# A change to a kernel

A Trainium2 kernel in raw Bass. Each change is traced through the code before it is run; then its result is given, and at the end why.

## The inputs

From the reference program:

~~~python
kernel_name = 'mk_hybrid_d1_jaxref_r8_64d692'
~~~

The reference program's inputs, by name, type and shape:

~~~text
L0_attn_a_x: float32 [16, 256, 128]
L0_attn_a_wq: float32 [128, 128]
L0_attn_a_bq: float32 [128]
L0_attn_a_wk: float32 [128, 128]
L0_attn_a_bk: float32 [128]
L0_attn_a_wv: float32 [128, 128]
L0_attn_a_bv: float32 [128]
L0_attn_a_wo: float32 [128, 128]
L0_attn_a_bo: float32 [128]
L0_attn_b_W_qkv: float32 [128, 384]
L0_attn_b_b_qkv: float32 [384]
L0_attn_b_W_proj: float32 [128, 128]
L0_attn_b_b_proj: float32 [128]
L0_ffn_Wr: float32 [128, 8]
L0_ffn_Wg: float32 [8, 128, 512]
L0_ffn_Wu: float32 [8, 128, 512]
L0_ffn_Wd: float32 [8, 512, 128]
~~~

## The kernel

This version passes the check below. Parts that the changes do not touch are left out, as marked.

~~~python
from contextlib import ExitStack
import concourse.bass as bass
from concourse import mybir
F32 = mybir.dt.float32
BF16 = mybir.dt.bfloat16
I32 = mybir.dt.int32
ALU = mybir.AluOpType
ACT = mybir.ActivationFunctionType
AX_X = mybir.AxisListType.X
P = 128
B, T, D = 16, 256, 128
H, HD = 16, 8
NBLK = B * T // P
TERMS = 6
ROWS = TERMS * HD
E, HID = 8, 512
HB = HID // P
G = 2
GBLK = NBLK // G
NT = 2 * GBLK + E - 1
CST_DESC, CST_TILE, CST_HEAD, CST_TRIU = 0, E, E + NT, E + NT + P
CST_COLS = CST_TRIU + P
TILES = G * NT
# ... lines 24 to 26 left out
PCH = 23
POS = [8 * (h // 8) + 4 * (h % 2) + (h % 8) // 2 for h in range(H)]
RING = 3
RSQRT_MAGIC = float(0x5F3759DF)
def after(eng, sem, value):
    if isinstance(value, int) and value <= 0:
        return
    eng.wait_ge(sem, value)
class Layer:
    pass
def build(nc, A, out):
    with ExitStack() as ctx:
# ... lines 39 to 49 left out
        psM = psum("psM")
# ... lines 51 to 53 left out
        mean_rstd = sb("mean_rstd", [P, NBLK, 2])
        bn6 = sb("bn6", [P, NBLK, 6])
        nwt = sb("nwt", [P, 3, NBLK])
        ident = sb("ident", [P, P])
# ... lines 58 to 60 left out
        xs = sb("xs", [P, 2, D])
        xT = [sb(f"xT{r}", [P, T]) for r in range(RING)]
        qk = sb("qk", [P, 2, T])
        rest = sb("rest", [P, 2, T])
        part = sb("part", [P, 2, 3, T], BF16)
        qst = [sb(f"qst{r}", [P, 8, T], BF16) for r in range(RING)]
        kst = [sb(f"kst{r}", [P, 8, T], BF16) for r in range(RING)]
# ... lines 68 to 76 left out
        head_ones = cst[:, CST_HEAD:CST_HEAD + P]
        absq = sb("absq", [P, T])
        junk = sb("junk", [P, 3, T])
        st = sb("st", [P, 4])
        row = sb("row", [1, 56])
        prow = sb("prow", [1, 8, H])
        half = sb("half", [1, 2, H])
# ... lines 84 to 93 left out
        zero = sb("zero", [P, D])
# ... lines 95 to 120 left out
        scr_part = dram("scr_part", (2, P, TERMS, T), BF16)
# ... lines 122 to 132 left out
        s_mset = sem("s_mset")
        s_cst = sem("s_cst")
        s_half = sem("s_half")
        s_lnB = sem("s_lnB")
# ... lines 137 to 142 left out
        r_gat = [[sem(f"R_gat{g}{q}") for q in range(4)] for g in range(G)]
        f_sem = {n: sem("F_" + n) for n in ["T_ps", "xT", "wg", "wu", "g", "u", "silu", "h", "y_ps", "y"]}
# ... lines 145 to 168 left out
        LB = layer("B", False)
# ... lines 170 to 172 left out
        def pe_setup(pe, L):
            s = L.s
            pe.wait_ge(s["wp"], 4)
            pe.wait_ge(s_const_dve, 2)
            for o in range(2):
# ... lines 178 to 183 stand in the diff
            rP, rS, rT, rO = c % 3, (c - 2) % 3, (c - 3) % 3, (c - 4) % 3
            cols = kcols(L)
# ... lines 186 to 218 left out
            for h in range(H):
# ... lines 220 to 265 left out
                if h == 1 and S_ and not L.causal:
# ... lines 267 to 269 left out
                    nc.tensor.matmul(psM[:, 0:2 * H], ones_row[0:1, 0:P],
                                     prow[0:1, 0:2, :].rearrange("p a h -> p (a h)"),
                                     start=True, stop=True, skip_group_check=True)
                    for u in range(2):
                        last = nc.tensor.matmul(psM[0:8, 2 * H + u:2 * H + u + 1],
                                                prow[0:1, 2, 8 * u:8 * u + 8], ones_row[0:1, 0:1],
# ... lines 276 to 298 stand in the diff
                    after(pe, s["m2"], 2 * bS + 1)
                    if P_:
                        after(pe, s["qk"], 2 * (j + 1))
                    else:
                        after(pe, s["qk"], 2 * B)
                    after(pe, s["v"], bS)
                    for k in range(2):
                        last = nc.tensor.matmul(psM[:, k * P:(k + 1) * P], xT[rS][:, k * P:(k + 1) * P],
# ... lines 307 to 323 stand in the diff
                        after(pe, s["m2"], 2 * (bT + 1))
# ... lines 325 to 347 left out
        def act_setup(act, L):
# ... lines 349 to 354 stand in the diff
            rP = c % 3
            cols = kcols(L)
            def split_copy(i):
# ... lines 358 to 360 left out
                src = qk if i == 0 else rest
                nc.scalar.activation(part[:, :, i, :], src[:], ACT.Copy).then_inc(s["split"], 1)
# ... lines 363 to 376 left out
            def evac_onT(qb):
                after(act, s["onT_ps"], 2 * bO + qb + 1)
                after(act, s["y"], 2 * bO + qb)
                nc.scalar.activation(onT[:], psN[:, 0:P], ACT.Copy).then_inc(s["onT"], 1)
            for h in range(H):
                if h == 1 and T_:
                    high_max(bT, 1, (c - 3) % 3)
# ... lines 384 to 400 stand in the diff
                    high_max(bS, 0, (c - 2) % 3)
# ... lines 402 to 405 left out
                if T_:
# ... lines 407 to 409 left out
                    if L.causal:
                        nc.scalar.activation(pT[:, g % 8, 0:cols], psT[g % 2][:, 0:cols], ACT.Exp,
                                             scale=float(HD) ** -0.5).then_inc(s["exp"], 1)
                    else:
                        i = POS[g]
                        r = (c - 3) % 3
                        nc.scalar.activation(pT[:, g % 8, 0:cols], psT[g % 2][:, 0:cols], ACT.Exp,
                                             scale=scb[r][:, 0, i:i + 1],
                                             bias=scb[r][:, 1, i:i + 1]).then_inc(s["exp"], 1)
# ... lines 419 to 436 stand in the diff
            s = L.s
            dve.wait_ge(s["w"], 16 * 4)
            for o in range(2):
                nc.vector.tensor_copy(L.w_perm[:, o, :].rearrange("p (a t i) -> p a t i", a=2, t=8),
# ... lines 441 to 446 stand in the diff
            rS = (c - 2) % 3
            C_ = not L.causal and 0 <= j - 1 < B
# ... lines 449 to 475 left out
            for h in range(H):
# ... lines 477 to 482 left out
                if S_:
# ... lines 484 to 486 left out
                    if h % 8 == 0:
                        if L.causal:
                            after(dve, s["mxu"], 2 * bS + u - 1)
                        else:
                            after(dve, s["mT"], 2 * bS + u - 1)
                    n = 3 if L.causal else 2
                    nc.vector.tensor_reduce(mx3[:, u, 0:n, pos:pos + 1].rearrange("p a b -> p (a b)"),
# ... lines 494 to 507 stand in the diff
                    normalise(0)
# ... lines 509 to 520 stand in the diff
                    after(dve, s["exp"], 16 * (j - 5) + 16)
                    nc.vector.tensor_copy(scb[r][:].rearrange("p a h -> p (a h)"),
# ... lines 523 to 543 stand in the diff
                    low_max(bS, 0, (c - 2) % 3)
                if h == 13 and V_:
                    after(dve, s["v_ps"], bS + 1)
                    after(dve, s["PV"], 4 * (bS - 2))
                    for k in range(2):
                        ins = nc.vector.tensor_tensor(
                            out=vp[rS][:, k, :, 0:HD], in0=psM[:, k * P:(k + 1) * P].rearrange("p (h c) -> p h c", c=HD),
                            in1=L.b_wide[:, 0, :].rearrange("p (h c) -> p h c", c=HD), op=ALU.add)
                    ins.then_inc(s["v"], 1)
                if h == 12 and O_:
                    normalise(1)
                if h == 14 and P_ and L.causal:
                    split_rest(1)
                if h == 15 and O_:
# ... lines 558 to 563 stand in the diff
            if L.pool_hook:
                L.pool_hook(pool, j, 0)
# ... lines 566 to 609 stand in the diff
                for h in range(H):
                    after(pool, s["exp"], 16 * bT + h + 1)
                    d = pT[:, (h ^ 1) % 8, 0:384].rearrange("p (a k) -> p a k", a=3)[:, 0:3:2, :]
                    nc.gpsimd.affine_select(out=d, in_=d, compare_op=ALU.is_ge, fill=0.0, base=0,
# ... lines 614 to 619 stand in the diff
            def max_rows(b, u, r):
# ... lines 621 to 624 left out
                for par in range(2):
                    sp.dma_start(qst[r][64 * par + ROWS:64 * par + ROWS + 2, 4 * u:4 * u + 4, :],
                                 scr_m[u, 4 * par:4 * par + 4].rearrange("t k q -> k t q")).then_inc(s["mrow"], 16)
            def beside(point):
# ... lines 629 to 667 stand in the diff
                ins = nc.vector.bn_stats(bn6[:, k, :], x[:, k, :])
            link(ins)
            for k in range(lo, hi):
                ins = nc.vector.bn_aggr(mean_rstd[:, k, :], bn6[:, k, :])
# ... lines 672 to 689 left out
        def ffn_over(eng, l):
            eng.wait_ge(f_sem["y"], TILES * (l + 1))
            for i in range(2):
                eng.wait_ge(f_st[i], tiles_done(i, TILES * (l + 1)))
        def layer_over(eng, L):
            s = L.s
            for name, count in (("x1", 2 * B), ("y", 2 * B), ("exp", 16 * B), ("PV", 4 * B), ("oT", 2 * B),
                                ("onT", 2 * B), ("stack", 64 * B), ("mrow", 64 * B), ("v", B), ("split", 4 * B),
                                ("pT", 16 * B)):
# ... lines 699 to 704 stand in the diff
                for k in (lo + 2 * h, lo + 2 * h + 1):
                    ins = nc.vector.bn_stats(bn6[:, k, :], x[:, k, :])
                if h == 7:
                    link(ins)
            elif h < 10:
                for k in range(lo + 8 * (h - 8), lo + 8 * (h - 7)):
                    ins = nc.vector.bn_aggr(mean_rstd[:, k, :], bn6[:, k, :])
                link(ins)
            elif h == 10:
                dve_ln_root(lo, lo + GBLK, done)
                dve.wait_ge(done, times)
# ... lines 716 to 736 left out
        def pe_counts(pe, n):
# ... lines 738 to 742 left out
            nc.tensor.matmul(ps[:, P:2 * P], onesb[:], rhs, start=True, stop=True,
                             skip_group_check=True).then_inc(r["cnt_ps"], 1)
        def pe_route(pe, l, k):
            n, free = 2 * l + 1, l * TILES + k + 1
            if k in (ROUTE_T, ROUTE_LG, ROUTE_CNT):
                pe.wait_ge(f_sem["xT"], free)
            if k == ROUTE_T:
                pe_tokens(pe, n, 3)
            if k == ROUTE_LG:
# ... lines 752 to 757 stand in the diff
            after(act, r["lg_ps"], 4 * (n - 1) + i + 1)
            nc.scalar.activation(xnT[i][:], psM[:], ACT.Copy).then_inc(r["T"], 1)
# ... lines 760 to 763 left out
        def act_route(act, l, k):
            if k == ROUTE_T:
# ... lines 766 to 771 stand in the diff
            nc.vector.tensor_copy(counts[:], psM[:, 0:2 * P]).then_inc(r["cnt"], 1)
            dve.wait_ge(r["cnt"], n + 1)
        def dve_logits(dve, n, lo, hi, count):
            r = r_sem
            dve.wait_ge(r["lg_ps"], 4 * n + hi)
# ... lines 777 to 780 left out
        def dve_route(dve, l, k):
# ... lines 782 to 797 left out
            if k == ROUTE_SLOT:
# ... lines 799 to 804 stand in the diff
            w = wgt[g]
            shape = [P, GBLK, E]
            desc = cst[:, CST_DESC:CST_DESC + E].unsqueeze(1).to_broadcast(shape)
# ... lines 808 to 876 left out
        def pool_gather(pool, n, pair):
# ... lines 878 to 884 left out
            nc.gpsimd.indirect_dma_start(
                gb[g][:, pair, :], None, eo[g],
                bass.IndirectOffsetOnAxis(ap=slot[g][:, i, k:k + 1], axis=0)).then_inc(r_gat[g][k // 4], 16)
        def pool_ffn(pool, l):
            n0 = l * TILES
            for pair in range(2 * GBLK):
# ... lines 891 to 898 stand in the diff
            nc.vector.scalar_tensor_tensor(out=blk, in0=gb[0][:, bass.ds(2 * k + i, 1), :], scalar=w,
                                           in1=blk, op0=ALU.mult, op1=ALU.add).then_inc(r_sem["x"], 1)
        def dve_combine_0(dve, l, k):
            n = 2 * l + 1
            dve_add_expert(n, k, 0)
            dve.wait_ge(r_sem["x"], 2 * GBLK * (n - 1) + 2 * k + 1)
            dve_add_expert(n, k, 1)
        def dve_combine_1(dve, n, q):
            dve.wait_ge(r_gat[1][q], 16 * 8 * (n // G + 1))
            for i in range(2):
                for k in range(4 * q, 4 * q + 4):
                    blk = x[:, GBLK + k, :]
                    nc.vector.scalar_tensor_tensor(out=blk, in0=gb[1][:, 2 * k + i, :], scalar=wgt[1][:, i, k:k + 1],
                                                   in1=blk, op0=ALU.mult, op1=ALU.add).then_inc(r_sem["x"], 1)
                dve.wait_ge(r_sem["x"], 2 * GBLK * n + 8 * q + 4 * (i + 1))
        def tile_loop(step, eng, l, before=None, behind=None):
# ... lines 915 to 926 left out
        def pe_tile(pe, l, k, p):
            f, n0 = f_sem, l * TILES
            def tokens(t, p):
                after(pe, f_ld[p], 8 * (n0 + t - p) + 16)
                after(pe, f["xT"], n0 + t)
                if t == ROUTE_T + 1:
                    after(pe, r_sem["T"], 4 * (2 * l + 2))
                if t == ROUTE_LG + 1:
# ... lines 935 to 940 stand in the diff
            if live(k, 0):
                after(pe, f["xT"], n0 + k + 1)
                after(pe, f["wg"], n0 + k + 1)
                after(pe, f["silu"], n0 + k - 1)
                for hb in range(HB):
                    cols = slice(hb * P, (hb + 1) * P)
                    last = nc.tensor.matmul(psS[p][:, cols], wgc[p][:, cols], xTt[p][:],
# ... lines 948 to 1022 left out
        def load_layer(sp, L, weights, biases):
            for i, (w, b) in enumerate(zip(weights, biases)):
# ... lines 1025 to 1027 left out
                sp.dma_start(L.b_in[0:1, i, :] if i < 2 else L.b_wide[:, i - 2, :],
                             row_ if i < 2 else row_.to_broadcast([P, D])).then_inc(done, 16)
        def sp_ffn(sp, l):
# ... lines 1031 to 1033 left out
            if l > 0:
                for g in range(G):
# ... lines 1036 to 1050 stand in the diff
                    if pair == 0:
                        pool.wait_ge(s_zfill, 16 * 8)
                    if pair < 2 * GBLK:
# ... lines 1054 to 1059 left out
        def sp_beside(sp, j, point):
# ... lines 1061 to 1080 left out
            if j in (15, 16):
                sp.wait_ge(s_zero, 1)
                t0, t1 = (NT * point // 4, NT * (point + 1) // 4)
                sp.dma_start(xg[j - 15].rearrange("(t p) d -> p t d", p=P)[:, t0:t1, :],
                             zero[:].unsqueeze(1).to_broadcast([P, t1 - t0, D])).then_inc(s_zfill, 16)
# ... lines 1086 to 1092 stand in the diff
                        pe.wait_ge(s_wffn, 16 * 17)
                        pe.wait_ge(s_half, 4)
                        pe.wait_ge(L.s["v"], B - 2)
                        if l == 1:
                            pe.wait_ge(L.s["bc"], 2 * (B - 1))
# ... lines 1098 to 1130 left out
        def dve_beside(l):
            n = 2 * l
            def hook(dve, j, h):
# ... lines 1134 to 1139 left out
                if l == 0 and j == 1 and h == 15:
                    dve.wait_ge(s_mset, 2 * RING)
                    nc.vector.memset(half[0:1, 0, :], -0.5).then_inc(s_half, 1)
                    nc.vector.memset(half[0:1, 1, :], 1.5).then_inc(s_half, 1)
# ... lines 1144 to 1152 stand in the diff
                        dve.wait_ge((LA, LB)[l].s["x1"], GBLK)
                    dve_ln_at(dve, h, 0, s_ln[n], 1)
# ... lines 1155 to 1175 left out
                if l == 0 and j == 18 and h == 15:
                    dve_setup(dve, LB)
            return hook
        LA.sp_hook = sp_beside
# ... lines 1180 to 1204 stand in the diff
            load_layer(sp, LA, [A["L0_attn_a_w" + c] for c in "qkvo"], [A["L0_attn_a_b" + c] for c in "qkvo"])
            sp.dma_start(x[:, 4:, :], x_dram[:, 4:, :]).then_inc(s_xrest, 16)
# ... lines 1207 to 1213 stand in the diff
            for q in range(4):
                lo = GBLK + 4 * q
                sp.wait_ge(r_sem["x"], 2 * GBLK * 3 + 8 * (q + 1))
                sp.dma_start(out_dram[:, lo:lo + 4, :], x[:, lo:lo + 4, :]).then_inc(s_out, 16)
            sp.wait_ge(s_out, 16 * 5)
        @block.gpsimd
        def _(pool):
# ... lines 1221 to 1227 left out
            for r in range(RING):
                if r == 0:
                    nc.gpsimd.memset(zero[:], 0.0).then_inc(s_zero, 1)
                ins = nc.gpsimd.memset(kst[r][:], -1.0)
            for r in range(RING):
                nc.gpsimd.memset(vp[r][:], 0.0).then_inc(s_mset, 1)
            pool.wait_ge(s_mset, RING)
            for r in range(RING):
                nc.gpsimd.memset(vp[r][:, :, :, HD:HD + 1], 1.0).then_inc(s_mset, 1)
# ... lines 1237 to 1243 stand in the diff
        @block.scalar
        def _(act):
            act_setup(act, LA)
            pipeline(act_step, act, LA)
            for l in range(2):
                layer_over(act, (LA, LB)[l])
                act.wait_ge(r_sem["slots"], 4 * l + 2)
                tile_loop(act_tile, act, l, before=act_route)
# ... lines 1252 to 1258 stand in the diff
            dve.wait_ge(s_xin, 16)
            dve_ln_stats(dve, 0, 4, s_lnA)
            dve.wait_ge(s_lnA, 1)
            dve.wait_ge(s_const, 4)
            nc.vector.tensor_copy(identb[:], ident[:]).then_inc(s_const_dve, 1)
            dve_setup(dve, LA)
            pipeline(dve_step, dve, LA)
            for l in range(2):
                layer_over(dve, (LA, LB)[l])
                dve_logits(dve, 2 * l + 1, 0, 3, 3 * l + 2)
# ... lines 1269 to 1275 stand in the diff
        def _(pe):
# ... lines 1277 to 1279 left out
            for l in range(2):
                layer_over(pe, (LA, LB)[l])
                pe.wait_ge(r_sem["slots"], 4 * l + 2)
                pe.wait_ge(LB.s["bcol"], 1)
# ... lines 1284 to 1290 stand in the diff
    c[:, CST_DESC:CST_DESC + E] = E - np.arange(E)
    c[:, CST_TILE:CST_TILE + NT] = P * np.arange(NT)
# ... lines 1293 to 1318 left out
~~~

## The check

Each version is built for the chip and then run in the instruction-level simulator with its race detector on. The run must end, and the outputs must be finite and agree with the reference within bounds. A version can fail by a data race, a semaphore race, a deadlock, NaN or inf, wrong values, a read of memory that it has not written, or a refusal by the build. The simulator fills memory that was never written with NaN and refuses most reads of bytes that still belong to an earlier tile. The race detector takes semaphore waits and drains, with what follows from them, as order. Queue order serves between TensorE's matmuls and transposes, except in the row-tile case below; on another engine it does not order a compute instruction's write after an earlier compute instruction's read, whatever the distance. It also counts as data races, when nothing orders them, two engines on one PSUM bank and 32-partition quadrant, reads included; two matmuls from different row tiles of one tiling mode into one bank and quadrant; and two Pool instructions in which different Q7 cores both read or both write the same 16 partitions, the cores being counted from each operand's start partition. A wait on an engine's compute instruction covers its earlier compute instructions. Most reads of SBUF or PSUM bytes last written under another tensor's name are refused, padding included.

## Change 1, to the kernel above

~~~diff
--- before.py
+++ after.py
@@ -178,6 +178,40 @@
                 last = nc.tensor.matmul(psM[:, o:o + 1], L.b_perm[0:1, o, :], ones_row[0:1, 0:1],
                                         start=(o == 0), stop=True, skip_group_check=True)
             last.then_inc(s["bcol_ps"], 1)
+        def pe_xT(pe, L, j):
+            s = L.s
+            after(pe, s["xs"], j + 1)
+            if not L.causal:
+                after(pe, s["bc"], 2 * (j - 1))
+                after(pe, s["row"], 4 * j)
+            after(pe, s["v"], j - 2)
+            after(pe, s["qk"], 2 * j)
+            after(pe, s["bcol"], 1)
+            after(pe, s["v_ps"], j - 4)
+            for k in range(2):
+                last = nc.tensor.transpose(psM[:, k * P:(k + 1) * P], xs[:, k, :], ident[:])
+            last.then_inc(s["xT_ps"], 1)
+        def pe_qk(pe, L, j):
+            s = L.s
+            after(pe, s["xT"], j + 1)
+            for o in range(2):
+                last = nc.tensor.matmul(psM[:, o * T:(o + 1) * T], L.w_perm[:, o, :], xT[j % 3][:],
+                                        start=(o == 0), stop=True, skip_group_check=True)
+            last.then_inc(s["qk_ps"], 1)
+        def pe_qsum(pe, L, j):
+            s = L.s
+            after(pe, s["col"], 4 * j + 2)
+            after(pe, s["v"], j - 1)
+            after(pe, s["bc"], 2 * (j - 1))
+            nc.tensor.matmul(psM[:, 0:T], head_ones, absq[:],
+                             start=True, stop=True, skip_group_check=True).then_inc(s["qsum_ps"], 1)
+        def pe_rows(pe, L, j):
+            s = L.s
+            after(pe, s["col"], 4 * j + 4)
+            after(pe, s["qsum"], j + 1)
+            for i in range(4):
+                last = nc.tensor.transpose(psM[0:1, i * P:(i + 1) * P], st[:, i:i + 1], ident[:])
+            last.then_inc(s["row_ps"], 1)
         def pe_step(pe, L, j, c, P_, V_, S_, T_, O_):
             s = L.s
             bS, bT, bO = j - 2, j - 3, j - 4
@@ -276,23 +310,9 @@
                                                 start=False, stop=True, skip_group_check=True)
                     last.then_inc(s["bc_ps"], 1)
                 if h == (2 if L.causal else 3) and P_:
-                    after(pe, s["xs"], j + 1)
-                    if not L.causal:
-                        after(pe, s["bc"], 2 * (j - 1))
-                        after(pe, s["row"], 4 * j)
-                    after(pe, s["v"], j - 2)
-                    after(pe, s["qk"], 2 * j)
-                    after(pe, s["bcol"], 1)
-                    after(pe, s["v_ps"], j - 4)
-                    for k in range(2):
-                        last = nc.tensor.transpose(psM[:, k * P:(k + 1) * P], xs[:, k, :], ident[:])
-                    last.then_inc(s["xT_ps"], 1)
+                    pe_xT(pe, L, j)
                 if h == 5 and P_:
-                    after(pe, s["xT"], j + 1)
-                    for o in range(2):
-                        last = nc.tensor.matmul(psM[:, o * T:(o + 1) * T], L.w_perm[:, o, :], xT[rP][:],
-                                                start=(o == 0), stop=True, skip_group_check=True)
-                    last.then_inc(s["qk_ps"], 1)
+                    pe_qk(pe, L, j)
                 if h == 12 and V_:
                     if not L.causal:
                         after(pe, s["bc"], 2 * (j - 1))
@@ -307,17 +327,9 @@
                                                 L.w_in[:, 2, :], start=(k == 0), stop=True, skip_group_check=True)
                     last.then_inc(s["v_ps"], 1)
                 if h == 14 and P_ and not L.causal:
-                    after(pe, s["col"], 4 * j + 2)
-                    after(pe, s["v"], bS + 1)
-                    after(pe, s["bc"], 2 * (j - 1))
-                    nc.tensor.matmul(psM[:, 0:T], head_ones, absq[:],
-                                     start=True, stop=True, skip_group_check=True).then_inc(s["qsum_ps"], 1)
+                    pe_qsum(pe, L, j)
                 if h == 15 and P_ and not L.causal:
-                    after(pe, s["col"], 4 * j + 4)
-                    after(pe, s["qsum"], j + 1)
-                    for i in range(4):
-                        last = nc.tensor.transpose(psM[0:1, i * P:(i + 1) * P], st[:, i:i + 1], ident[:])
-                    last.then_inc(s["row_ps"], 1)
+                    pe_rows(pe, L, j)
                 if h == 4 and O_:
                     after(pe, s["oT"], 2 * bO + 2)
                     if T_:
@@ -349,6 +361,31 @@
             act.wait_ge(L.s["bcol_ps"], 1)
             nc.scalar.activation(L.b_col[:], psM[:, 0:2], ACT.Copy).then_inc(L.s["bcol"], 1)
             act.wait_ge(L.s["bcol"], 1)
+        def act_xT(act, L, j):
+            after(act, L.s["xT_ps"], j + 1)
+            after(act, L.s["v_ps"], j - 2)
+            nc.scalar.activation(xT[j % 3][:], psM[:, 0:T], ACT.Copy).then_inc(L.s["xT"], 1)
+        def act_qk(act, L, j, o):
+            s = L.s
+            after(act, s["qk_ps"], j + 1)
+            after(act, s["split"], 4 * j)
+            if not L.causal:
+                after(act, s["col"], 4 * j)
+            nc.scalar.activation(qk[:, o, :], psM[:, o * T:(o + 1) * T], ACT.Identity,
+                                 bias=L.b_col[:, o:o + 1]).then_inc(s["qk"], 1)
+        def act_abs(act, L, j):
+            after(act, L.s["qk"], 2 * j + 2)
+            after(act, L.s["qsum_ps"], j)
+            nc.scalar.activation(absq[:], qk[:, 0, :], ACT.Abs).then_inc(L.s["col"], 1)
+        def act_sum(act, L, j, i):
+            s = L.s
+            after(act, s["row_ps"], j)
+            after(act, s["col"], 4 * j)
+            src = (qk[:, 0, :], qk[:, 1, :], xT[j % 3][:])[i - 1]
+            if i == 3:
+                after(act, s["xT"], j + 1)
+            nc.scalar.activation(junk[:, i - 1, :], src, ACT.Square if i == 1 else ACT.Abs,
+                                 accum_out=st[:, i:i + 1]).then_inc(s["col"], 1)
         def act_step(act, L, j, c, P_, V_, S_, T_, O_):
             s = L.s
             bS, bT, bO = j - 2, j - 3, j - 4
@@ -384,17 +421,9 @@
                 if h == 2 and O_:
                     evac_oT(bO, 1)
                 if h == (3 if L.causal else 4) and P_:
-                    after(act, s["xT_ps"], j + 1)
-                    after(act, s["v_ps"], j - 2)
-                    nc.scalar.activation(xT[rP][:], psM[:, 0:T], ACT.Copy).then_inc(s["xT"], 1)
+                    act_xT(act, L, j)
                 if h in (6, 7) and P_:
-                    after(act, s["qk_ps"], j + 1)
-                    after(act, s["split"], 4 * j)
-                    if not L.causal:
-                        after(act, s["col"], 4 * j)
-                    for o in (h - 6,):
-                        nc.scalar.activation(qk[:, o, :], psM[:, o * T:(o + 1) * T], ACT.Identity,
-                                             bias=L.b_col[:, o:o + 1]).then_inc(s["qk"], 1)
+                    act_qk(act, L, j, h - 6)
                 if h == 7 and O_:
                     evac_onT(0)
                 if h == 10 and S_:
@@ -419,18 +448,9 @@
                 if h in (9, 12) and P_ and L.causal:
                     split_copy(h // 12)
                 if h == 8 and P_ and not L.causal:
-                    after(act, s["qk"], 2 * j + 2)
-                    after(act, s["qsum_ps"], j)
-                    nc.scalar.activation(absq[:], qk[:, 0, :], ACT.Abs).then_inc(s["col"], 1)
+                    act_abs(act, L, j)
                 if h in (4, 10, 11) and P_ and not L.causal:
-                    i = {4: 3, 10: 1, 11: 2}[h]
-                    after(act, s["row_ps"], j)
-                    after(act, s["col"], 4 * j)
-                    src = (qk[:, 0, :], qk[:, 1, :], xT[rP][:])[i - 1]
-                    if i == 3:
-                        after(act, s["xT"], j + 1)
-                    nc.scalar.activation(junk[:, i - 1, :], src, ACT.Square if i == 1 else ACT.Abs,
-                                         accum_out=st[:, i:i + 1]).then_inc(s["col"], 1)
+                    act_sum(act, L, j, {4: 3, 10: 1, 11: 2}[h])
                 if h == 13 and T_:
                     evac_oT(bT, 0)
         def dve_setup(dve, L):
@@ -441,6 +461,40 @@
                                       L.w_in[:, o, :].rearrange("p (t a i) -> p a t i", a=2, t=8)).then_inc(s["wp"], 1)
                 nc.vector.tensor_copy(L.b_perm[:, o, :].rearrange("p (a t i) -> p a t i", a=2, t=8),
                                       L.b_in[:, o, :].rearrange("p (t a i) -> p a t i", a=2, t=8)).then_inc(s["wp"], 1)
+        def dve_xs(dve, L, j):
+            after(dve, L.s["xT_ps"], j)
+            for k in range(2):
+                blk = 2 * j + k
+                ins = nc.vector.tensor_scalar(xs[:, k, :].unsqueeze(1), x[:, bass.ds(blk, 1), :],
+                                              mean_rstd[:, bass.ds(blk, 1), 0:1].rearrange("p a b -> p (a b)"),
+                                              mean_rstd[:, bass.ds(blk, 1), 1:2].rearrange("p a b -> p (a b)"),
+                                              ALU.subtract, ALU.mult)
+            ins.then_inc(L.s["xs"], 1)
+        def dve_seed(dve, L, b):
+            s = L.s
+            after(dve, s["pool"], PCH * b + 2)
+            nc.vector.tensor_scalar(prow[0:1, 6, :].bitcast(I32), prow[0:1, 4, :].bitcast(I32), 1, None,
+                                    ALU.logical_shift_right).then_inc(s["seed"], 1)
+            after(dve, s["seed"], 2 * b + 1)
+            nc.vector.tensor_scalar(prow[0:1, 7, :].bitcast(I32), prow[0:1, 6, :].bitcast(I32), -1.0,
+                                    RSQRT_MAGIC, ALU.mult, ALU.add).then_inc(s["seed"], 1)
+        def dve_qmax(dve, L, j):
+            after(dve, L.s["qsum_ps"], j + 1)
+            after(dve, L.s["row_ps"], j)
+            nc.vector.tensor_reduce(st[:, 0:1], psM[:, 0:T], AX_X, ALU.max).then_inc(L.s["qsum"], 1)
+        def dve_rows(dve, L, j):
+            s = L.s
+            after(dve, s["row_ps"], j + 1)
+            after(dve, s["pool"], PCH * j)
+            for i, op in enumerate((ALU.max, ALU.add, ALU.max)):
+                for u in range(2):
+                    src = psM[0:1, i * P:(i + 1) * P].rearrange("p (a u t i) -> p u a t i", a=2, u=2, i=HD)
+                    ins = nc.vector.tensor_reduce(
+                        row[0:1, 16 * i + 8 * u:16 * i + 8 * u + 8].rearrange("p (a t) -> p a t", a=2),
+                        src[:, u], AX_X, op)
+                ins.then_inc(s["row"], 1)
+            nc.vector.tensor_reduce(row[0:1, 48:49], psM[0:1, 3 * P:4 * P], AX_X,
+                                    ALU.max).then_inc(s["row"], 1)
         def dve_step(dve, L, j, c, P_, V_, S_, T_, O_):
             s = L.s
             bS, bT, bO = j - 2, j - 3, j - 4
@@ -494,14 +548,7 @@
                                             psS[h % 2][:, 0:kcols(L)].rearrange("p (a k) -> p a k", a=n),
                                             AX_X, ALU.max).then_inc(s["mx"], 1)
                 if h == 0 and P_:
-                    after(dve, s["xT_ps"], j)
-                    for k in range(2):
-                        blk = 2 * j + k
-                        ins = nc.vector.tensor_scalar(xs[:, k, :].unsqueeze(1), x[:, bass.ds(blk, 1), :],
-                                                      mean_rstd[:, bass.ds(blk, 1), 0:1].rearrange("p a b -> p (a b)"),
-                                                      mean_rstd[:, bass.ds(blk, 1), 1:2].rearrange("p a b -> p (a b)"),
-                                                      ALU.subtract, ALU.mult)
-                    ins.then_inc(s["xs"], 1)
+                    dve_xs(dve, L, j)
                 if h == 2 and T_:
                     low_max(bT, 1, (c - 3) % 3)
                 if h == 5 and O_:
@@ -509,12 +556,7 @@
                 if h == 9 and O_:
                     residual(0)
                 if h == 3 and C_:
-                    after(dve, s["pool"], PCH * (j - 1) + 2)
-                    nc.vector.tensor_scalar(prow[0:1, 6, :].bitcast(I32), prow[0:1, 4, :].bitcast(I32), 1, None,
-                                            ALU.logical_shift_right).then_inc(s["seed"], 1)
-                    after(dve, s["seed"], 2 * j - 1)
-                    nc.vector.tensor_scalar(prow[0:1, 7, :].bitcast(I32), prow[0:1, 6, :].bitcast(I32), -1.0,
-                                            RSQRT_MAGIC, ALU.mult, ALU.add).then_inc(s["seed"], 1)
+                    dve_seed(dve, L, j - 1)
                 if h == 1 and S_ and not L.causal:
                     r = (c - 2) % 3
                     after(dve, s["bc_ps"], j - 1)
@@ -523,21 +565,9 @@
                                           psM[:, 0:2 * H]).then_inc(s["bc"], 1)
                     nc.vector.tensor_copy(neg_shift[r][:], psM[0:8, 2 * H:2 * H + 2]).then_inc(s["bc"], 1)
                 if h == 14 and P_ and not L.causal:
-                    after(dve, s["qsum_ps"], j + 1)
-                    after(dve, s["row_ps"], j)
-                    nc.vector.tensor_reduce(st[:, 0:1], psM[:, 0:T], AX_X, ALU.max).then_inc(s["qsum"], 1)
+                    dve_qmax(dve, L, j)
                 if h == 15 and P_ and not L.causal:
-                    after(dve, s["row_ps"], j + 1)
-                    after(dve, s["pool"], PCH * j)
-                    for i, op in enumerate((ALU.max, ALU.add, ALU.max)):
-                        for u in range(2):
-                            src = psM[0:1, i * P:(i + 1) * P].rearrange("p (a u t i) -> p u a t i", a=2, u=2, i=HD)
-                            ins = nc.vector.tensor_reduce(
-                                row[0:1, 16 * i + 8 * u:16 * i + 8 * u + 8].rearrange("p (a t) -> p a t", a=2),
-                                src[:, u], AX_X, op)
-                        ins.then_inc(s["row"], 1)
-                    nc.vector.tensor_reduce(row[0:1, 48:49], psM[0:1, 3 * P:4 * P], AX_X,
-                                            ALU.max).then_inc(s["row"], 1)
+                    dve_rows(dve, L, j)
                 if h == 11 and P_ and L.causal:
                     split_rest(0)
                 if h == 10 and S_:
@@ -558,6 +588,45 @@
                     residual(1)
                 if L.dve_hook:
                     L.dve_hook(dve, j, h)
+        def pool_xb(pool, L, j):
+            after(pool, L.s["xs"], j + 1)
+            two = x[:, 2 * j:2 * j + 2, :]
+            nc.gpsimd.tensor_tensor(out=two, in0=two, in1=L.b_wide[:, 1, :].unsqueeze(1).to_broadcast([P, 2, D]),
+                                    op=ALU.add).then_inc(L.s["xb"], 1)
+        def pool_chain(pool, L, b):
+            s = L.s
+            S2, C, NC, KK, V, W, SH, Y = (prow[0:1, i, :] for i in range(8))
+            q_row, fro, k_col = (row[0:1, 16 * i:16 * i + 16] for i in range(3))
+            inf_x = row[0:1, 48:49].to_broadcast([1, H])
+            m05, p15 = half[0:1, 0, :], half[0:1, 1, :]
+            mul, add = ALU.mult, ALU.add
+            ops = [(W, fro, inf_x, mul), (V, W, inf_x, mul)]
+            ops += [(NC, q_row, q_row, mul), (KK, k_col, k_col, mul), (NC, NC, KK, add), (NC, NC, m05, mul)]
+            for it in range(3):
+                src = Y if it == 0 else S2
+                ops += [(W, src, src, mul), (W, W, V, mul), (W, W, m05, mul), (W, W, p15, add), (S2, src, W, mul)]
+            ops += [(S2, S2, S2, add), (C, NC, S2, mul)]
+            assert len(ops) == PCH
+            after(pool, s["row"], 4 * (b + 1))
+            after(pool, s["bc_ps"], b)
+            for n, (o, a, b_, op) in enumerate(ops):
+                if n > 0:
+                    after(pool, s["pool"], PCH * b + n)
+                if n == 6:
+                    after(pool, s["seed"], 2 * (b + 1))
+                nc.gpsimd.tensor_tensor(out=o, in0=a, in1=b_, op=op).then_inc(s["pool"], 1)
+        def pool_split(pool, L, j):
+            s = L.s
+            nothing = zero[:, 0:1].unsqueeze(2).to_broadcast([P, 2, T])
+            after(pool, s["qk"], 2 * (j + 1))
+            after(pool, s["scr_w"], 96 * j)
+            for n, (o, a, b_, op) in enumerate(((part[:, :, 0, :], qk[:], nothing, ALU.add),
+                                                (rest[:], qk[:], part[:, :, 0, :], ALU.subtract),
+                                                (part[:, :, 1, :], rest[:], nothing, ALU.add),
+                                                (part[:, :, 2, :], rest[:], part[:, :, 1, :], ALU.subtract))):
+                if n > 0:
+                    after(pool, s["split"], 4 * j + n)
+                nc.gpsimd.tensor_tensor(out=o, in0=a, in1=b_, op=op).then_inc(s["split"], 1)
         def pool_step(pool, L, j, c, P_, V_, S_, T_, O_):
             s = L.s
             bT = j - 3
@@ -566,44 +635,13 @@
             if P_:
                 if j == 0:
                     pool.wait_ge(s["w_vo"], 16 * 4)
-                after(pool, s["xs"], j + 1)
-                two = x[:, 2 * j:2 * j + 2, :]
-                nc.gpsimd.tensor_tensor(out=two, in0=two, in1=L.b_wide[:, 1, :].unsqueeze(1).to_broadcast([P, 2, D]),
-                                        op=ALU.add).then_inc(s["xb"], 1)
+                pool_xb(pool, L, j)
             if not L.causal and 0 <= j - 1 < B:
-                S2, C, NC, KK, V, W, SH, Y = (prow[0:1, i, :] for i in range(8))
-                q_row, fro, k_col = (row[0:1, 16 * i:16 * i + 16] for i in range(3))
-                inf_x = row[0:1, 48:49].to_broadcast([1, H])
-                m05, p15 = half[0:1, 0, :], half[0:1, 1, :]
-                mul, add = ALU.mult, ALU.add
-                ops = [(W, fro, inf_x, mul), (V, W, inf_x, mul)]
-                ops += [(NC, q_row, q_row, mul), (KK, k_col, k_col, mul), (NC, NC, KK, add), (NC, NC, m05, mul)]
-                for it in range(3):
-                    src = Y if it == 0 else S2
-                    ops += [(W, src, src, mul), (W, W, V, mul), (W, W, m05, mul), (W, W, p15, add), (S2, src, W, mul)]
-                ops += [(S2, S2, S2, add), (C, NC, S2, mul)]
-                assert len(ops) == PCH
-                after(pool, s["row"], 4 * j)
-                after(pool, s["bc_ps"], j - 1)
-                for n, (o, a, b_, op) in enumerate(ops):
-                    if n > 0:
-                        after(pool, s["pool"], PCH * (j - 1) + n)
-                    if n == 6:
-                        after(pool, s["seed"], 2 * j)
-                    nc.gpsimd.tensor_tensor(out=o, in0=a, in1=b_, op=op).then_inc(s["pool"], 1)
+                pool_chain(pool, L, j - 1)
             if not L.causal:
                 L.pool_hook(pool, j, 1)
             if not L.causal and P_:
-                nothing = zero[:, 0:1].unsqueeze(2).to_broadcast([P, 2, T])
-                after(pool, s["qk"], 2 * (j + 1))
-                after(pool, s["scr_w"], 96 * j)
-                for n, (o, a, b_, op) in enumerate(((part[:, :, 0, :], qk[:], nothing, ALU.add),
-                                                    (rest[:], qk[:], part[:, :, 0, :], ALU.subtract),
-                                                    (part[:, :, 1, :], rest[:], nothing, ALU.add),
-                                                    (part[:, :, 2, :], rest[:], part[:, :, 1, :], ALU.subtract))):
-                    if n > 0:
-                        after(pool, s["split"], 4 * j + n)
-                    nc.gpsimd.tensor_tensor(out=o, in0=a, in1=b_, op=op).then_inc(s["split"], 1)
+                pool_split(pool, L, j)
             if not L.causal:
                 L.pool_hook(pool, j, H)
             if L.causal and T_:
@@ -614,6 +652,32 @@
                                             pattern=[[0, 2], [1, P]], channel_multiplier=-1).then_inc(s["pT"], 1)
                     if L.pool_hook:
                         L.pool_hook(pool, j, h + 1)
+        def sp_terms(sp, L, b, o):
+            s = L.s
+            if o == 0:
+                after(sp, s["split"], 4 * (b + 1))
+                after(sp, s["stack"], 64 * b)
+            q3 = part[:, 0, :, :]
+            k3 = part[:, 1, :, :]
+            if o == 0:
+                sp.dma_start(scr_part[0, :, 0:3, :], q3).then_inc(s["scr_w"], 16)
+                sp.dma_start(scr_part[0, :, 3:5, :], q3[:, 0:2, :]).then_inc(s["scr_w"], 16)
+                sp.dma_start(scr_part[0, :, 5:6, :], q3[:, 0:1, :]).then_inc(s["scr_w"], 16)
+            else:
+                sp.dma_start(scr_part[1, :, 0:3:2, :], k3[:, 0:1, :].to_broadcast([P, 2, T])).then_inc(s["scr_w"], 16)
+                sp.dma_start(scr_part[1, :, 1:4:2, :], k3[:, 0:2, :]).then_inc(s["scr_w"], 16)
+                sp.dma_start(scr_part[1, :, 4:6, :], k3[:, 1:3, :]).then_inc(s["scr_w"], 16)
+        def sp_stack(sp, L, b, o):
+            s, r = L.s, b % 3
+            if o == 0:
+                after(sp, s["scr_w"], 96 * (b + 1))
+                after(sp, s["ST"], 16 * (b - 2))
+                after(sp, s_mset, 2 * RING)
+            st = (qst, kst)[o]
+            for par in range(2):
+                sp.dma_start(st[r][64 * par:64 * par + ROWS, :, :],
+                             scr_part[o, 64 * par:64 * par + 64].rearrange("(t i) r q -> (i r) t q", t=8)
+                             ).then_inc(s["stack"], 16)
         def sp_step(sp, L, j, c, P_, V_, S_, T_, O_):
             s = L.s
             bS, bT = j - 2, j - 3
@@ -629,39 +693,24 @@
                 if L.sp_hook:
                     L.sp_hook(sp, j, point)
             stack = 0 <= j - 1 < B
-            b, r = j - 1, (c - 1) % 3
             if stack:
-                after(sp, s["split"], 4 * (b + 1))
-                after(sp, s["stack"], 64 * b)
-                q3 = part[:, 0, :, :]
-                k3 = part[:, 1, :, :]
-                sp.dma_start(scr_part[0, :, 0:3, :], q3).then_inc(s["scr_w"], 16)
-                sp.dma_start(scr_part[0, :, 3:5, :], q3[:, 0:2, :]).then_inc(s["scr_w"], 16)
-                sp.dma_start(scr_part[0, :, 5:6, :], q3[:, 0:1, :]).then_inc(s["scr_w"], 16)
-                sp.dma_start(scr_part[1, :, 0:3:2, :], k3[:, 0:1, :].to_broadcast([P, 2, T])).then_inc(s["scr_w"], 16)
-                sp.dma_start(scr_part[1, :, 1:4:2, :], k3[:, 0:2, :]).then_inc(s["scr_w"], 16)
-                sp.dma_start(scr_part[1, :, 4:6, :], k3[:, 1:3, :]).then_inc(s["scr_w"], 16)
+                for o in range(2):
+                    sp_terms(sp, L, j - 1, o)
             beside(0)
             if T_:
                 max_rows(bT, 1, (c - 3) % 3)
             if stack:
-                after(sp, s["scr_w"], 96 * (b + 1))
-                after(sp, s["ST"], 16 * (b - 2))
-                after(sp, s_mset, 2 * RING)
-                for o, st in enumerate((qst, kst)):
-                    for par in range(2):
-                        sp.dma_start(st[r][64 * par:64 * par + ROWS, :, :],
-                                     scr_part[o, 64 * par:64 * par + 64].rearrange("(t i) r q -> (i r) t q", t=8)
-                                     ).then_inc(s["stack"], 16)
+                for o in range(2):
+                    sp_stack(sp, L, j - 1, o)
             beside(1)
             if S_:
                 max_rows(bS, 0, (c - 2) % 3)
             beside(2)
             beside(3)
-        def pipeline(step, eng, L):
+        def pipeline(step, eng, L, first=0):
             def flags(j):
                 return [0 <= j < B] + [0 <= j - d < B for d in (2, 2, 3, 4)]
-            for j in range(B + 4):
+            for j in range(first, B + 4):
                 step(eng, L, j, j % 3, *flags(j))
         def dve_ln_moments(dve, lo, hi):
             for k in range(lo, hi):
@@ -699,6 +748,13 @@
                 eng.wait_ge(s[name], count)
         def logit_bank(g, i):
             return psO[0] if g == 1 and i < 3 else psM
+        AHEAD = NT + 29
+        AHEAD_XS = (AHEAD, AHEAD + 2)
+        AHEAD_XT = (AHEAD + 1, AHEAD + 3)
+        AHEAD_QK = (AHEAD + 2, AHEAD + 6)
+        AHEAD_ABS = (AHEAD + 3, AHEAD + 7)
+        AHEAD_QSUM = (AHEAD + 4, AHEAD + 8)
+        AHEAD_ROWS = (AHEAD + 5, AHEAD + 9)
         ROUTE_LN, ROUTE_XN, ROUTE_T, ROUTE_LG, ROUTE_PICK, ROUTE_CNT, ROUTE_SLOT = 0, 2, 3, 4, 5, 7, 8
         def dve_ln_at(dve, h, lo, done, times):
             if h < 8:
@@ -752,6 +808,17 @@
                 pe_logits(pe, n, 3)
             if k == ROUTE_CNT:
                 pe_counts(pe, n)
+            for b in range(2 if l == 0 else 0):
+                if k in (AHEAD_XT[b], AHEAD_QK[b], AHEAD_QSUM[b], AHEAD_ROWS[b]):
+                    pe.wait_ge(f_sem["xT"], free)
+                if k == AHEAD_XT[b]:
+                    pe_xT(pe, LB, b)
+                if k == AHEAD_QK[b]:
+                    pe_qk(pe, LB, b)
+                if k == AHEAD_QSUM[b]:
+                    pe_qsum(pe, LB, b)
+                if k == AHEAD_ROWS[b]:
+                    pe_rows(pe, LB, b)
         def act_tokens(act, n, i):
             r = r_sem
             act.wait_ge(r["T_ps"], 4 * n + i + 1)
@@ -766,6 +833,18 @@
                 act_tokens(act, 2 * l + 1, 3)
             if k == ROUTE_CNT:
                 act_weights(act, 2 * l + 1)
+            for b in range(2 if l == 0 else 0):
+                if k == AHEAD_XT[b]:
+                    act_xT(act, LB, b)
+                if k == AHEAD_QK[b]:
+                    act_sum(act, LB, b, 3)
+                    act_qk(act, LB, b, 0)
+                    act_qk(act, LB, b, 1)
+                if k == AHEAD_ABS[b]:
+                    act_abs(act, LB, b)
+                    act_sum(act, LB, b, 1)
+                if k == AHEAD_QSUM[b]:
+                    act_sum(act, LB, b, 2)
         def dve_counts(dve, n):
             r = r_sem
             dve.wait_ge(r["cnt_ps"], n + 1)
@@ -799,6 +878,13 @@
                 dve_route_part(dve, n, 2)
             if ROUTE_SLOT < k <= ROUTE_SLOT + 5:
                 dve_route_part(dve, n, k - ROUTE_SLOT + 2)
+            for b in range(2 if l == 0 else 0):
+                if k == AHEAD_QSUM[b]:
+                    dve_qmax(dve, LB, b)
+                if k == AHEAD_ROWS[b]:
+                    dve_rows(dve, LB, b)
+            if l == 0 and k == AHEAD_ROWS[0] + 2:
+                dve_seed(dve, LB, 0)
         def dve_route_part(dve, n, stage):
             g = n % G
             r = r_sem
@@ -891,8 +977,14 @@
                 pool.wait_ge(f_sem["y"], n0 + ROUTE_SLOT + 4 + 3 * pair // 4)
                 pool_scatter(pool, 2 * l + 1, pair)
             for pair in range(2 * GBLK):
-                pool.wait_ge(f_sem["y"], n0 + NT + pair + 1)
+                pool.wait_ge(f_sem["y"], n0 + NT + 2 * pair // 3 + 1)
                 pool_gather(pool, 2 * l, pair)
+            if l == 0:
+                pool_xb(pool, LB, 0)
+                pool_split(pool, LB, 0)
+                pool_xb(pool, LB, 1)
+                pool_chain(pool, LB, 0)
+                pool_split(pool, LB, 1)
         def dve_add_expert(n, k, i):
             blk = x[:, bass.ds(k, 1), :]
             w = wgt[0][:, i, bass.ds(k, 1)]
@@ -935,6 +1027,15 @@
                     after(pe, r_sem["lg"], 3 * l + 3)
                 if t == ROUTE_CNT + 1:
                     after(pe, r_sem["cnt"], 2 * l + 2)
+                for b in range(2 if l == 0 else 0):
+                    if t == AHEAD_XT[b] + 1:
+                        after(pe, LB.s["xT"], b + 1)
+                    if t == AHEAD_QK[b] + 1:
+                        after(pe, LB.s["qk"], 2 * (b + 1))
+                    if t == AHEAD_QSUM[b] + 1:
+                        after(pe, LB.s["qsum"], b + 1)
+                    if t == AHEAD_ROWS[b] + 1:
+                        after(pe, LB.s["row"], 4 * (b + 1))
                 nc.tensor.transpose(psM[:, 0:P], xin[p][:], ident[:]).then_inc(f["T_ps"], 1)
             if k == 0:
                 tokens(0, 0)
@@ -1036,15 +1137,19 @@
                     for q in range(4):
                         sp.wait_ge(r_gat[g][q], 16 * 8 * l)
             for k in range(TILES + 2):
+                if l == 0 and k in (AHEAD + 6, AHEAD + 7):
+                    sp_terms(sp, LB, 0, k - AHEAD - 6)
+                if l == 0 and k in (AHEAD + 8, AHEAD + 9):
+                    sp_stack(sp, LB, 0, k - AHEAD - 8)
                 if k == NT - 2:
                     dispatched(1)
                 sp_tile(sp, l, k, k % 2, int(k + 2 >= NT), int(k - 2 >= NT))
         def pool_beside(l):
             s = (LA, LB)[l].s
             def hook(pool, j, h):
-                if l == 1 and j < 5:
+                if l == 1 and j < 7:
                     lo, hi = {0: (0, 2), 1: (2, 4), H: (4, 7)}[h]
-                    for pair in range(7 * j + lo, min(7 * j + hi, 2 * GBLK)):
+                    for pair in range(7 * (j - 2) + lo, min(7 * (j - 2) + hi, 2 * GBLK)):
                         pool_gather(pool, 1, pair)
                 if l == 0 and j in (17, 18):
                     pair = 17 * (j - 17) + h
@@ -1086,7 +1191,7 @@
         def pe_beside(l):
             L, n = (LA, LB)[l], 2 * l
             def hook(pe, j, h):
-                if j == 1 and h == 15:
+                if (j, h) == ((1, 15), (2, 0))[l]:
                     pe.wait_ge(L.s["w_vo"], 64)
                 if j == 16 and 2 <= h < 6:
                     if h == 2:
@@ -1144,9 +1249,9 @@
                     dve.wait_ge(s_cst, 16)
                     nc.vector.memset(onesb[:], 1.0).then_inc(s_half, 1)
                     nc.vector.tensor_copy(triu[:], cst[:, CST_TRIU:CST_TRIU + P]).then_inc(s_half, 1)
-                if l == 1 and (j, h) in ((3, 7), (4, 7), (5, 7), (6, 0)):
-                    dve_combine_1(dve, 1, j - 3)
-                if l == 1 and j == 6:
+                if l == 1 and (j, h) in ((4, 4), (5, 4), (6, 4), (7, 2)):
+                    dve_combine_1(dve, 1, j - 4)
+                if l == 1 and j == 7:
                     dve_ln_at(dve, h, GBLK, s_lnB, 2)
                 if j == 14:
                     if h == 0:
@@ -1180,25 +1285,23 @@
         for l, L in enumerate((LA, LB)):
             L.pe_hook, L.act_hook, L.dve_hook, L.pool_hook = pe_beside(l), act_beside(l), dve_beside(l), pool_beside(l)
         def dve_behind(dve, l, k):
-            q, at = divmod(k - NT - 11, 8)
-            if 0 <= q < 3 and at % 2 == 0:
-                blocks = [4 * q + at // 2]
-            elif q == 3 and at < 2:
-                blocks = [12 + 2 * at, 13 + 2 * at]
-            else:
-                blocks = []
-            for b in blocks:
-                if b % 4 == 0:
-                    dve.wait_ge(r_gat[0][b // 4], 16 * 8 * (l + 1))
-                dve_combine_0(dve, l, b)
-            if l == 0 and k >= TILES - 2:
-                dve_ln_tail(dve, l, k - TILES + 2)
+            at = k - NT
+            for q, first in enumerate((8, 14, 19, 24)):
+                each = 2 if q == 3 else 1
+                for b in range(4 * q, 4 * q + 4):
+                    if at == first + (b - 4 * q) // each:
+                        if b % 4 == 0:
+                            dve.wait_ge(r_gat[0][q], 16 * 8 * (l + 1))
+                        dve_combine_0(dve, l, b)
+            if l == 0 and 26 <= at < 29:
+                dve_ln_tail(dve, l, at - 26)
+            if l == 0 and k in AHEAD_XS:
+                dve_xs(dve, LB, k // (AHEAD + 2))
         def dve_ln_tail(dve, l, i):
             if i == 0:
                 dve.wait_ge(r_sem["x"], 2 * GBLK * (2 * l + 1))
-            if i < 3:
-                for h in ((0, 1, 2, 3, 4), (5, 6, 7, 8), (9, 10))[i]:
-                    dve_ln_at(dve, h, 0, s_lnB, 1)
+            for h in ((0, 1, 2, 3, 4), (5, 6, 7, 8), (9, 10))[i]:
+                dve_ln_at(dve, h, 0, s_lnB, 1)
         @block.sync
         def _(sp):
             sp.dma_start(x[:, 0:4, :], x_dram[:, 0:4, :]).then_inc(s_xin, 16)
@@ -1207,7 +1310,7 @@
             sp.dma_start(cst[:], A["const"]).then_inc(s_cst, 16)
             pipeline(sp_step, sp, LA)
             sp_ffn(sp, 0)
-            pipeline(sp_step, sp, LB)
+            pipeline(sp_step, sp, LB, 2)
             sp_ffn(sp, 1)
             sp.wait_ge(r_sem["x"], 2 * GBLK * 3)
             sp.dma_start(out_dram[:, 0:GBLK, :], x[:, 0:GBLK, :]).then_inc(s_out, 16)
@@ -1237,7 +1340,7 @@
             pipeline(pool_step, pool, LA)
             pool_ffn(pool, 0)
             pool.wait_ge(s_half, 2)
-            pipeline(pool_step, pool, LB)
+            pipeline(pool_step, pool, LB, 2)
             pool_ffn(pool, 1)
             for pair in range(2 * GBLK):
                 pool_gather(pool, 3, pair)
@@ -1252,7 +1355,7 @@
                 if l == 0:
                     ffn_over(act, 0)
                     act.wait_ge(r_sem["x"], 2 * GBLK)
-                    pipeline(act_step, act, LB)
+                    pipeline(act_step, act, LB, 2)
         @block.vector
         def _(dve):
             nc.vector.memset(ones_row[:], 1.0).then_inc(s_const_dve, 1)
@@ -1269,7 +1372,7 @@
                 dve.wait_ge(r_sem["slots"], 4 * l + 2)
                 tile_loop(dve_tile, dve, l, before=dve_route, behind=dve_behind)
                 if l == 0:
-                    pipeline(dve_step, dve, LB)
+                    pipeline(dve_step, dve, LB, 2)
             for q in range(4):
                 dve_combine_1(dve, 3, q)
         @block.tensor
@@ -1284,7 +1387,7 @@
                 tile_loop(pe_tile, pe, l, before=pe_route)
                 if l == 0:
                     ffn_over(pe, 0)
-                    pipeline(pe_step, pe, LB)
+                    pipeline(pe_step, pe, LB, 2)
 def constants():
     import numpy as np
     c = np.zeros((P, CST_COLS), np.float32)
~~~

### Trace

1. Hunks in order.
 - PE: `pe_xT`, `pe_qk`, `pe_qsum`, `pe_rows` are lifted out of `pe_step`; `xT[rP]` becomes `xT[j % 3]`, `bS + 1` becomes `j - 1`. All use psM.
 - ACT: `act_xT`, `act_qk`, `act_abs`, `act_sum` are lifted (xT, qk, absq, junk, st).
 - DVE: `dve_xs`, `dve_seed`, `dve_qmax`, `dve_rows` are lifted (xs, prow, st, row).
 - Pool: `pool_xb`, `pool_chain`, `pool_split`. SP: `sp_terms(o)`, `sp_stack(o)`.
 - `pipeline` gains `first`; layer B starts at j = 2 on all engines.
 - AHEAD constants; route hooks of PE, ACT, DVE run layer B's batches 0 and 1 inside tile loop l = 0. `pool_ffn`, `sp_ffn` and `dve_behind` get their parts.
 - `pe_tile` tokens get psM guards. Gathers and combines are retimed; pool and DVE layer-B hooks move by one or two steps; the PE hook moves to (2, 0).

2. Constants. GBLK = 16, NT = 32 + 7 = 39, TILES = 78, AHEAD = 68. XS = 68, 70; XT = 69, 71; QK = 70, 74; ABS = 71, 75; QSUM = 72, 76; ROWS = 73, 77; seed at k = 75. All are at most 77, so if the loop visits 0 to 77 every one is met. The body of `tile_loop` is left out; the old code used `k >= TILES - 2` with i < 3, so `behind` at k = 76, 77, 78 was met, which indicates at least 78 for `behind`.

3. Are the lifted bodies equal? `v` count: bS + 1 = j - 1, equal. `pool_chain(b = j-1)`: row 4(b+1) = 4j, bc_ps b, seed 2(b+1): equal. `dve_seed(b)`: PCH*b + 2, seed 2b + 1 = 2j - 1: equal. `sp_stack` r = b % 3 equals (c - 1) % 3. Equal.

4. What do steps j = 0 and 1 of layer B skip? At j = 0: xs, xT, qk, abs, sums, qsum, rows, xb, split. At j = 1: the same for batch 1, plus chain(0), seed(0), terms(0), stack(0). V_ needs j >= 2. The first-bc block at h = 1 needs S_. So j = 2 is to do chain(1), seed(1), terms(1), stack(1), and it does: `pool_chain(pool, L, j - 1)`, `C_` true at j = 2. The one step left is `pool.wait_ge(s["w_vo"], 16 * 4)` at j = 0, which for LB now never runs.

5. Who then orders the Pool read of `L.b_wide[:, 1, :]` in `pool_xb(pool, LB, 0)`? For LA, b_wide is loaded by DMA in `load_layer`, `L.b_wide[:, i - 2, :]` with `.then_inc(done, 16)`, for i = 2, 3. By the four DMAs for i in 2, 3, `done` is presumably w_vo, counted to 64. `pool_xb` waits only `xs >= j + 1`. xs is DVE: `dve_xs` waits xT_ps j and follows `dve_setup(dve, LB)` which waits `s["w"] >= 64`, the q and k loads. That says nothing of w_vo. Does another wait on Pool carry it? `pool_ffn` waits on f_sem["y"], gathers and scatters. A PE wait on `LB.s["w_vo"]` existed at (1, 15) and moves to (2, 0) of layer B, later than this. Other possible carriers: when and where LB's weights are loaded. LB's loads are not printed; they lie in a left-out part of `sp_beside` or nearby.

6. Can a later SP event carry the DMA's completion to Pool? SP merely issuing later DMAs does not: the Trainium skill states that DMAs on one queue are not ordered in completion and only the full semaphore count shows the data landed. If SP itself waits on w_vo somewhere, then xin tile loads (f_ld) would pass the order through PE, DVE or ACT to y and so to Pool. `layer_over` waits only x1, y, exp, PV, oT, onT, stack, mrow, v, split, pT of the layer that ended, LA for l = 0. Printed hooks name `pe.wait_ge(s_wffn, ...)`, `s_half`, `L.s["v"]`; none names LB.w_vo. `pool.wait_ge(s_half, 2)` before the pipeline is no DMA count of LB either.

7. Left-out places that could hold a wait: lines 1221 to 1227 and 1277 to 1283 (one of which is `pe.wait_ge(LB.s["bcol"], 1)`), 1054 to 1080, 878 to 898. bcol derives from wp, thus from `w` only. The removed line stood for LB at j = 0, just as `pool.wait_ge(s["w_vo"], 16 * 4)` for both layers, which indicates that the authors ordered the Pool read of b_wide by that wait. On DVE, b_wide[:, 0] is read at h = 13 of V_, ordered through the PE w_vo wait and v_ps; no Pool path goes through it before `pool_xb(0)`.

8. In time the loads land far earlier: LB's setup occurs at j = 18 of layer A, so the values would be right. The check's detector, though, counts waits and what follows from them, so values do not close the question. The write `L.b_wide` by DMA and the Pool read have no printed wait on LB's `w_vo` between them; whether another wait orders them is left open.

9. Other places: psM in the tile loop. At k = 69 PE waits `f_sem["xT"] >= free`, so ACT has evacuated psM up to token k; `tokens(t)` for t = 70 waits LB xT >= 1. With k = 70: qk writes psM, then token 71 waits qk >= 2. k = 71: xT(1) transposes, token 72 waits xT >= 2. k = 72 qsum, token 73 waits qsum >= 1. k = 73 rows, token 74 waits row >= 4. k = 74 qk, token 75 waits qk >= 4. k = 76 and 77 follow suit; token 78 does not exist, so row(1) is read by DVE while PE goes on to `pe_step` j = 2, whose first psM write, the bc at h = 1, needs the chain of batch 1, which waits row >= 8. Closed.

10. Deadlock trial. `pe_xT(1)`: bc 0, row >= 4 and qk >= 2. But row(0) comes at k = 73 and `pe_xT(LB, 1)` runs at k = 71: `after(pe, s["row"], 4 * j)` with j = 1 is 4. PE would wait at k = 71 for `dve_rows(0)`, which waits `row_ps >= 1`, which PE issues at k = 73.

11. Is step 10 right that b = 1 has XT at 71? `AHEAD_XT = (AHEAD + 1, AHEAD + 3)` gives 69 and 71; ROWS gives 73 and 77. Within `pe_route` the wait is on `pe_xT(pe, LB, 1)` with `if not L.causal`. LB is `layer("B", False)`; the second argument's meaning is in a left-out line. Layer B reading as causal or not: `L.pool_hook(pool, j, H)` is used by l = 1 with keys {0, 1, H}, and hooks with points 1 and H run only under `if not L.causal`; `pe_qsum` is used for LB and only non-causal steps use it. So LB is non-causal and the wait runs.

12. Can row reach 4 otherwise? Semaphore `row` belongs to the layer (`s = L.s`), and its only printed increments are `dve_rows`: four per batch. `dve_rows(LB, 0)` runs at DVE k = 73 and waits `row_ps >= 1`. `row_ps` is incremented only by `pe_rows`, on PE at k = 73 for b = 0. PE executes in order, k = 71 before k = 73, so the wait at k = 71 is never met. The wait also guards psM from the row reads, which in the old order (rows(0) before xT(1)) was already past.

13. Does the `tile_loop` unroll Python-wise for these k, so that k == 71 is really reached on PE? Comparisons `k == AHEAD_XT[b]` are Python tests, as for `ROUTE_T`; the loop body is left out. If a hardware loop swallowed k = 71, neither batch's work would be issued and layer B at j = 2 would still wait for it, so the run hangs all the same.

14. Forecast. The wait `row >= 4` in `pe_xT(LB, 1)` at k = 71 depends on `pe_rows(LB, 0)` at k = 73 of the same queue: certain on every schedule, so tiles stop for ever. The b_wide read of step 5 is reached by Pool only after its gathers, which need `y >= 39 + 20 + 1 = 60` at pair 31, so it could be met before the stall, and reported as a race if nothing orders it. That one is possible; the hang is certain. The forecast is a hang.

Verdict before the run: it deadlocks (chance of passing: 4 in 100).

### Result

The version deadlocked.

~~~text
DeadlockException: Deadlock detected!
simulate(): machine quiescent with 12 timeline(s) still parked — deadlock:
  Core 0: PE waits for DVE, DVE waits for ACT, ACT waits for PE.
  Core 0: PE is stuck at I-24298 (EventSemaphore, just before kernel.py:192): B_row (Sem238) is 0 and must be >= 4. DVE I-13626 (TensorReduce, kernel.py:492) would add 1, but comes 13 instructions after I-13598, where DVE is stuck; 63 more instructions would add to it.
  Core 0: DVE is stuck at I-13598 (EventSemaphore, just before kernel.py:1107): F_silu (Sem146) is 71 and must be >= 72. ACT I-6944 (Activation, kernel.py:1086) would add 1, but comes 7 instructions after I-6926, where ACT is stuck; 84 more instructions would add to it.
  Core 0: ACT is stuck at I-6926 (Activation, kernel.py:367): B_xT_ps (Sem205) is 1 and must be >= 2. PE I-24300 (Matmult, kernel.py:192) would add 1, but comes 2 instruction
~~~

## Trying a fix

Steps 10 to 12 found it: B_row is 0 where `pe_xT(pe, LB, 1)` at k = 71 wants 4, ahead of `pe_rows(pe, LB, 0)` at k = 73. Batch 1 must lose that wait. Step 5's lost wait on `w_vo` is restored before `pool_xb`.

~~~diff
--- before.py
+++ after.py
@@ -184,5 +184,6 @@
             if not L.causal:
                 after(pe, s["bc"], 2 * (j - 1))
-                after(pe, s["row"], 4 * j)
+                if j > 1:
+                    after(pe, s["row"], 4 * j)
             after(pe, s["v"], j - 2)
             after(pe, s["qk"], 2 * j)
@@ -981,4 +982,5 @@
                 pool_gather(pool, 2 * l, pair)
             if l == 0:
+                pool.wait_ge(LB.s["w_vo"], 16 * 4)
                 pool_xb(pool, LB, 0)
                 pool_split(pool, LB, 0)
~~~

Batch 0's rows now follow batch 1's transpose, so no row read is outstanding at k = 71; token 74 still waits for row 4 before psM is written again. From j = 2 the wait stays. The Pool wait asks for the count that layer B's step 0 asked for, and its loads are likely issued during layer A. The remaining risk is a hidden fault in the left-out tile loop or a setup wait lost with steps 0 and 1. A pass is the likelier outcome. Chance of passing: 76 in 100.

The patched version passed the check.

The run bears out the cure: layer B's batch 1 passes k = 71 (not run on a chip). "Batch 1 must lose that wait" is too strong: moving its stages behind `pe_rows(pe, LB, 0)` would serve too, and the patch keeps the change's stage order. That token 74 guards psM rests on the left-out loop. The `w_vo` hunk was not run alone, so its need is unproven; at worst it is one extra wait.

## Why change 1 failed

The deciding rule comes from the code: an in-order queue cannot satisfy a wait whose increment depends on a later entry of that queue. Before the change, batch 0's rows went out at h = 15 of step 0 and batch 1's transposes at h = 3 of step 1, so the `row` wait could be met and kept psM from being overwritten before DVE read the rows. The waits are real semaphore waits, so a chip would hang too (not run).

The trace in hindsight. The forecast was right; steps 10 and 12 decided it. The message's ring closes through silu and `xT_ps`, while step 12's runs through `row_ps`; the code has both.

Step 9, "needs the chain of batch 1, which waits row >= 8", is false. Layer B's first bc, at j = 2, is batch 0's: DVE waits `bc_ps >= 1` there, and `pool_chain(1)` itself waits `bc_ps >= 1`. So it needs chain 0, which waits `row >= 4`, and PE's own wait in the lines left out ahead of it, `row >= 8`. The printed `ffn_over(pe, 0)` before the pipeline may guard batch 1's row reads through `y`, but which engine raises `y`, and when, is in left-out lines.

Step 6, "none names LB.w_vo", is false: `pe.wait_ge(L.s["w_vo"], 64)` at (2, 0) does for l = 1, though too late for `pool_xb`.

Steps 2, 5 to 7 and 13 lean on left-out lines. The patched version has a Pool wait on `w_vo`, so its pass does not settle whether the race of step 5 was there. Step 7 also lists shown lines, 885 to 898 and 1280 to 1283, among the left-out places, and its "removed line" still stands in `pool_step`: layer B only no longer reaches it.

Step 11, "hooks with points 1 and H run only under `if not L.causal`", is false: the causal branch calls `L.pool_hook(pool, j, h + 1)` for h from 0 to 15, which covers 1 and H. Its conclusion that LB is non-causal holds, since the message shows PE stuck on `B_row`.

To carry over. When stages of a software pipeline are hoisted into another loop at hand-picked steps, list each engine's new queue order and check that no cross-batch wait, such as batch 1's `row >= 4`, depends, directly or through other engines, on work issued later on the waiting queue.
